# A change to a kernel

A Trainium2 kernel in raw Bass. Each change is traced through the code before it is run; then its result is given, and at the end why.

## The inputs

From the reference program:

~~~python
kernel_name = 'mk_adaln_d1_jaxref_r4_21b4d1'
~~~

The reference program's inputs, by name, type and shape:

~~~text
L0_attn_x: float32 [1, 4096, 512]
L0_attn_w_qkv: float32 [512, 1536]
L0_attn_w_out: float32 [512, 512]
L0_attn_ln_scale: float32 [32]
L0_attn_ln_bias: float32 [32]
L0_ffn_w_gate: float32 [512, 2048]
L0_ffn_w_up: float32 [512, 2048]
L0_ffn_w_down: float32 [2048, 512]
L0_c: float32 [1, 512]
L0_wmod: float32 [512, 3072]
~~~

## The kernel

This version passes the check below. Parts that the changes do not touch are left out, as marked.

~~~python
from contextlib import ExitStack
import numpy as np
import concourse.bass as bass
from concourse import mybir
# ... lines 5 to 13 stand in the diff
H = 16
D = E // H
INNER = 2048
KT = E // P
NB = N // P
CHUNK = 512
NCH = N // CHUNK
BPC = CHUNK // P
HPG = P // D
NG = H // HPG
EPS = 1e-5
START = 1
ROPE_BASE = 10000.0
def setup_phase(nc, keep, ins):
    with ExitStack() as ctx:
        sb = lambda name, shape, dt=F32: ctx.enter_context(nc.sbuf_tensor(name, shape, dt))
        sem = lambda name: ctx.enter_context(nc.semaphore(name))
        ident, gate_a, gate_b, cols = keep["ident"], keep["gate_a"], keep["gate_b"], keep["cols"]
        c_col = sb("c_col", [P, KT])
        silu_c = sb("silu_c", [P, KT])
        silu_wide = sb("silu_wide", [P, KT, P])
        wmod = sb("wmod", [P, KT, 6 * E])
        mod = sb("mod", [P, 6, E])
        gate_abs = sb("gate_abs", [P, 2, E])
        gate_neg = sb("gate_neg", [P, 2, E])
        gate_sign = sb("gate_sign", [P, 2, E])
        picked = sb("picked", [P, 4 * KT, P])
        mod_ps = [ctx.enter_context(nc.psum_tensor(f"mod_ps{s}", [P, E], F32)) for s in range(6)]
# ... lines 42 to 54 left out
        def _(sp):
            sp.dma_start(c_col[:, :], ins["c"].rearrange("o (k p) -> p (o k)", p=P), allow_slow_non_contiguous=True).then_inc(c_loaded, 16)
            for s in range(6):
                sp.dma_start(wmod[:, :, s * E:(s + 1) * E], wmod_v[:, :, s * E:(s + 1) * E]).then_inc(wmod_loaded[s], 16)
            for h in range(HPG):
                sp.dma_start(keep["qk_scale"][h * D:(h + 1) * D, :], ins["ln_scale"].unsqueeze(1)).then_inc(cols_loaded, 16)
                sp.dma_start(keep["qk_bias"][h * D:(h + 1) * D, :], ins["ln_bias"].unsqueeze(1)).then_inc(cols_loaded, 16)
# ... lines 62 to 80 left out
        def _(pe):
            pe.wait_ge(wide_done, 1)
            for s in range(6):
                pe.wait_ge(wmod_loaded[s], 16)
                for k in range(KT):
                    mm = pe.matmul(mod_ps[s][:, :], silu_wide[:, k, :], wmod[:, k, s * E:(s + 1) * E],
# ... lines 87 to 89 left out
        def _(dve):
# ... lines 91 to 98 left out
            steps = 0
# ... lines 100 to 110 left out
def projection_phase(nc, keep, ins, qk_scr, v_scr):
    with ExitStack() as ctx:
        sb = lambda name, shape, dt=F32: ctx.enter_context(nc.sbuf_tensor(name, shape, dt))
        pb = lambda name, shape: ctx.enter_context(nc.psum_tensor(name, shape, F32))
        sem = lambda name: ctx.enter_context(nc.semaphore(name))
        ident, cols, eps = keep["ident"], keep["cols"], keep["eps"]
# ... lines 117 to 120 left out
        x_in = [sb(f"x_in{i}", [P, E]) for i in range(2)]
# ... lines 122 to 126 left out
        xn = [sb(f"xn{i}", [P, E]) for i in range(2)]
        hT = [sb(f"hT{i}", [P, KT, P]) for i in range(2)]
# ... lines 129 to 148 left out
        x_loaded = [sem(f"x_loaded{i}") for i in range(2)]
# ... lines 150 to 154 left out
        xn_ready = sem("xn_ready")
        xT_ready = sem("xT_ready")
        hT_ready = sem("hT_ready")
# ... lines 158 to 170 left out
        turned = sem("turned")
# ... lines 172 to 177 left out
        x_v = ins["x"].rearrange("o (t p) e -> (o t) p e", p=P)
# ... lines 179 to 184 left out
        def steps(eng, step):
# ... lines 186 to 192 left out
        def wait(eng, s, value):
            if not isinstance(value, int) or value > 0:
                eng.wait_ge(s, value)
        def dmas(t, par):
            return (t - par) * 8
# ... lines 198 to 226 left out
        def _(pe):
            def step(s, par):
                if live(s + 1):
# ... lines 230 to 232 left out
                    for k in range(KT):
                        mm = pe.transpose(xT_ps[:, k, :], xn[1 - par][:, k * P:(k + 1) * P], ident[:, :])
                    mm.then_inc(xT_ready, 1)
                if live(s - 3):
# ... lines 237 to 239 left out
                    for c in range(QK // P):
                        mm = pe.transpose(qkT_ps[:, c * P:(c + 1) * P], qkn[:, c * HPG:(c + 1) * HPG, :], ident[:, :])
                    mm.then_inc(turned, 1)
                if live(s):
# ... lines 244 to 247 left out
                    for c in range(2):
                        for k in range(KT):
                            mm = pe.matmul(qk_ps[par][:, c * H:(c + 1) * H, :], hT[par][:, k, :],
# ... lines 251 to 253 left out
                    for k in range(KT):
                        mm = pe.matmul(v_ps[:, :], hT[par][:, k, :], wqkv[:, k, 2 * E:3 * E],
# ... lines 256 to 330 left out
        def _(act):
            def step(s, par):
                odd = 1 - par
                if live(s - 2):
# ... lines 335 to 337 left out
                    act.activation(csq[:, :, :], cent[par][:, :, :], ACT.Square).then_inc(csq_ready, 1)
                if live(s - 3):
                    t = s - 3
                    wait(act, turned, t + 1)
                    wait(act, round_ready, t)
                    wait(act, rest_ready, t)
                    act.activation(qkT[:, :], qkT_ps[:, :], ACT.Identity, bias=keep["qk_bias"][:, :],
                                   scale=keep["qk_scale"][:, :]).then_inc(qkT_ready, 1)
                if live(s - 1):
                    t = s - 1
                    wait(act, v_summed, t + 1)
                    wait(act, v_stored[odd], dmas(t, odd))
                    act.activation(v_out[odd][:, :], v_ps[:, :], ACT.Copy).then_inc(v_ready, 1)
                if live(s - 2):
                    t = s - 2
                    wait(act, hvar_ready, t + 1)
                    act.activation(hstd[:, :], hvar[:, :], ACT.Sqrt, bias=eps[:, :], scale=1.0 / D).then_inc(hstd_ready, 1)
                if live(s + 2):
                    t = s + 2
                    wait(act, xstat_done, t * 2 + 2)
                    act.activation(x_std[:, :], x_mv[:, 1:2], ACT.Sqrt, bias=eps[:, :]).then_inc(xstd_done, 1)
            steps(act, step)
        @block.gpsimd
        def _(pool):
            def step(s, par):
                odd = 1 - par
                if live(s - 1):
# ... lines 365 to 368 left out
                    pool.tensor_tensor(rot[:, :, :], rot_cos[:, :, :], rot_sin[:, :, :], ALU.add).then_inc(rot_ready, 1)
                if live(s - 3):
                    t = s - 3
                    wait(pool, round_ready, t + 1)
                    wait(pool, rest_stored[odd], dmas(t, odd))
                    pool.tensor_tensor(qk_rest[odd][:, :, :].rearrange("p c n -> p (c n)"), qkT[:, :],
                                       qk_round[odd][:, :, :].rearrange("p c n -> p (c n)").bitcast(F32),
                                       ALU.subtract).then_inc(rest_ready, 1)
                if live(s - 1):
                    t = s - 1
                    wait(pool, hmean_ready, t + 1)
                    wait(pool, qkn_ready, t - 1)
                    wait(pool, csq_ready, t - 1)
# ... lines 382 to 388 stand in the diff
        QBUF, SQBUF, POWBUF, LAG = 4, 3, 5, 3
        PAIR = 2
        HALVES = HPG // PAIR
        k_stack = sb("k_stack", [P, HPG, N], F32R)
        v_grp = sb("v_grp", [P, NB, P])
        q_stack = [sb(f"q_stack{i}", [P, HPG, CHUNK], F32R) for i in range(QBUF)]
        squares = [sb(f"squares{i}", [P, PAIR, CHUNK]) for i in range(SQBUF)]
        powers = [sb(f"powers{i}", [P, PAIR, CHUNK]) for i in range(POWBUF)]
# ... lines 397 to 402 stand in the diff
        k_loaded = [sem(f"k_loaded{c}") for c in range(NCH)]
        q_loaded = [sem(f"q_loaded{i}") for i in range(QBUF)]
        kv_free = sem("kv_free")
        q_free = sem("q_free")
# ... lines 407 to 409 left out
        masked_ready = sem("masked_ready")
        select_open = sem("select_open")
        powers_ready = sem("powers_ready")
        powers_used = sem("powers_used")
# ... lines 414 to 419 stand in the diff
        chunk_end = [max(u for u, x in enumerate(half_steps) if x[0] == j) for j in range(NCH)]
        last_use = {max(u for u, x in enumerate(half_steps) if x[1] == BPC * c + BPC - 1): c for c in range(NCH)}
        def first_query(u):
            j, i, _ = half_steps[u]
            return max(0, i - BPC * j) * P
        k_src = qk_scr[:, E:2 * E, :].rearrange("a (g h d) n -> a g d h n", g=NG, h=HPG)
# ... lines 426 to 431 stand in the diff
        block = ctx.enter_context(nc.Block())
        @block.sync
        def _(sp):
            with sp.Fori(0, NG) as g:
                for c in range(NCH):
                    sp.wait_ge(kv_free, g * NCH + (c + 1))
                    for a, part in enumerate(K_PARTS):
                        sp.dma_start(k_stack[a * D:(a + 1) * D, :, c * CHUNK:(c + 1) * CHUNK].bitcast(F32),
                                     k_src[part, g, :, :, c * CHUNK:(c + 1) * CHUNK]).then_inc(k_loaded[c], 16)
                    sp.dma_start(v_grp[:, c * BPC:(c + 1) * BPC, :],
                                 v_src[g, :, c * BPC:(c + 1) * BPC, :]).then_inc(k_loaded[c], 16)
                    sp.wait_ge(ones_ready, 1)
                    sp.wait_ge(q_free, g * NCH + (c + 1))
# ... lines 445 to 450 stand in the diff
            pe.sem_inc(kv_free, NCH)
            pe.sem_inc(q_free, QBUF)
            pe.wait_ge(ones_ready, 1)
            def scores(g, u):
                j, i, half = half_steps[u]
                n0 = first_query(u)
                if i == 0 and half == 0:
                    pe.wait_ge(q_loaded[j % QBUF], (g * (NCH // QBUF) + (j // QBUF + 1)) * (16 * len(Q_PARTS)))
                if i == BPC * j and half == 0:
                    pe.wait_ge(k_loaded[j], (g + 1) * (16 * KV_DMAS))
                pe.wait_ge(squares_ready, g * U + max(u - 1, 0) + START)
                for h in range(PAIR):
                    hh = half * PAIR + h
                    mm = pe.matmul(score_ps[u % 2][:, h, n0:], k_stack[:, hh, i * P:(i + 1) * P],
                                   q_stack[j % QBUF][:, hh, n0:], start=True, stop=True)
                mm.then_inc(scores_ready, 1)
            def weigh(g, st):
                j, i, _ = half_steps[HALVES * st]
                n0 = first_query(HALVES * st)
                first, last = i == 0, i == BPC * (j + 1) - 1
                if first:
                    pe.wait_ge(att_ready, g * NCH + max(j - 1, 0) + START)
                for half in range(HALVES):
                    u = HALVES * st + half
                    pe.wait_ge(powers_ready, g * U + (u + 1) + START)
                    for h in range(PAIR):
                        hh = half * PAIR + h
                        mm = pe.matmul(num_ps[j % 2][hh * D:(hh + 1) * D, n0:], v_grp[:, i, hh * D:(hh + 1) * D],
                                       powers[u % POWBUF][:, h, n0:], start=first, stop=last)
                if HALVES * st + 1 in last_use:
                    mm.then_inc(kv_free, 1)
                for half in range(HALVES):
                    u = HALVES * st + half
                    for h in range(PAIR):
                        hh = half * PAIR + h
                        mm = pe.matmul(den_ps[j % 2][hh * D:(hh + 1) * D, n0:], ones[:, :],
                                       powers[u % POWBUF][:, h, n0:], start=first, stop=last)
                        if h == 0 and u in chunk_end:
                            mm.then_inc(q_free, 1)
                    mm.then_inc(powers_used, 1)
            with pe.Fori(0, NG) as g:
# ... lines 492 to 498 left out
        def _(act):
            act.sem_inc(squares_ready, START)
            with act.Fori(0, NG) as g:
                for u in range(U):
                    n0 = first_query(u)
                    act.wait_ge(scores_ready, g * U + (u + 1))
                    act.wait_ge(powers_ready, g * U + max(u - SQBUF + 1, 0) + START)
                    act.activation(squares[u % SQBUF][:, :, n0:], score_ps[u % 2][:, :, n0:], ACT.Square).then_inc(squares_ready, 1)
        @block.gpsimd
        def _(pool):
            with pool.Fori(0, NG) as g:
                for n, u in enumerate(diagonals):
                    n0 = first_query(u)
                    pool.wait_ge(squares_ready, g * U + (u + 1) + START)
                    pool.sem_inc(select_open, 1)
                    corner = squares[u % SQBUF][:, :, n0:n0 + P]
                    pool.affine_select(out=corner, in_=corner, compare_op=ALU.is_ge, fill=0.0, base=0,
                                       pattern=[[0, PAIR], [1, P]], channel_multiplier=-1).then_inc(masked_ready, 1)
                    if u in chunk_end:
# ... lines 518 to 523 stand in the diff
        def _(dve):
            dve.sem_inc(powers_ready, START)
            dve.sem_inc(att_ready, START)
            dve.memset(ones[:, :], 1.0).then_inc(ones_ready, 1)
            def normalise(g, j):
                dve.wait_ge(powers_used, g * U + (chunk_end[j] + 1) + START)
                dve.reciprocal(inv_den[:, :], den_ps[j % 2][:, :]).then_inc(inverse_ready, 1)
                dve.wait_ge(inverse_ready, g * NCH + (j + 1))
                if j >= 2:
                    dve.wait_ge(att_stored[j % 2], (g * (NCH // 2) + j // 2) * 16)
                dve.tensor_tensor(att[j % 2][:, :], num_ps[j % 2][:, :], inv_den[:, :], ALU.mult).then_inc(att_ready, 1)
            with dve.Fori(0, NG) as g:
                for u in range(U):
                    j, i, half = half_steps[u]
                    n0 = first_query(u)
                    if u in diagonals:
                        dve.wait_ge(masked_ready, g * len(diagonals) + (diagonals.index(u) + 1))
                    else:
                        dve.wait_ge(squares_ready, g * U + (u + 1) + START)
                    dve.wait_ge(powers_used, g * U + max(u - POWBUF + 1, 0) + START)
                    sq = squares[u % SQBUF][:, :, n0:]
# ... lines 545 to 592 stand in the diff
        norm_open = sem("norm_open")
        std_ready = sem("std_ready")
# ... lines 595 to 600 stand in the diff
        hid_ready = sem("hid_ready")
        size_ready = sem("size_ready")
# ... lines 603 to 783 stand in the diff
    att_scr = nc.dram_tensor("att_scr", [E, N], F32).ap()
    with ExitStack() as ctx:
        sb = lambda name, shape: ctx.enter_context(nc.sbuf_tensor(name, shape, F32))
        keep = {
            "ident": sb("ident", [P, P]),
            "gate_a": sb("gate_a", [P, E]),
            "gate_b": sb("gate_b", [P, E]),
            "cols": sb("cols", [P, 4, KT]),
# ... lines 792 to 801 stand in the diff
    "ln_bias": "L0_attn_ln_bias", "w_gate": "L0_ffn_w_gate", "w_up": "L0_ffn_w_up", "w_down": "L0_ffn_w_down",
    "c": "L0_c", "wmod": "L0_wmod",
}
def rope_table():
    inv_freq = np.float32(1.0) / np.power(np.float32(ROPE_BASE), np.arange(0, D, 2, dtype=np.float32) / np.float32(D))
# ... lines 807 to 810 left out
def kernel(**inputs):
# ... lines 812 to 816 left out
    ins = {name[3:]: nc.dram_tensor(name, a.shape, mybir.dt.from_np(a.dtype), kind="ExternalInput").ap()
           for name, a in arrays.items()}
    out = nc.dram_tensor("out", (1, N, E), F32, kind="ExternalOutput").ap()
    adaln_kernel(nc, ins, out)
    r = _run(nc, [arrays], core_ids=[0])
    return r.results[0]["out"]
~~~

## The check

Each version is built for the chip and then run in the instruction-level simulator with its race detector on. The run must end, and the outputs must be finite and agree with the reference within bounds. A version can fail by a data race, a semaphore race, a deadlock, NaN or inf, wrong values, a read of memory that it has not written, or a refusal by the build. The simulator fills memory that was never written with NaN and refuses most reads of bytes that still belong to an earlier tile. The race detector takes semaphore waits and drains, with what follows from them, as order. Queue order serves between TensorE's matmuls and transposes, except in the row-tile case below; on another engine it does not order a compute instruction's write after an earlier compute instruction's read, whatever the distance. It also counts as data races, when nothing orders them, two engines on one PSUM bank and 32-partition quadrant, reads included; two matmuls from different row tiles of one tiling mode into one bank and quadrant; and two Pool instructions in which different Q7 cores both read or both write the same 16 partitions, the cores being counted from each operand's start partition. A wait on an engine's compute instruction covers its earlier compute instructions. Most reads of SBUF or PSUM bytes last written under another tensor's name are refused, padding included.

## Change 1, to the kernel above

~~~diff
--- before.py
+++ after.py
@@ -5,9 +5,12 @@
 F32 = mybir.dt.float32
 F32R = mybir.dt.float32r
 BF16 = mybir.dt.bfloat16
+F16 = mybir.dt.float16
+I32 = mybir.dt.int32
 ALU = mybir.AluOpType
 ACT = mybir.ActivationFunctionType
 AX = mybir.AxisListType
+RMAX = bass.bass_isa.ReduceOp.max
 P = 128
 N = 4096
 E = 512
@@ -382,7 +385,7 @@
                     pool.tensor_tensor(cent[odd][:, :, :], rot[:, :, :],
                                        hmean[:, :].unsqueeze(2).broadcast_to([P, QKH, D]), ALU.subtract).then_inc(cent_ready, 1)
             steps(pool, step)
-def attention_phase(nc, keep, qk_scr, v_scr, att_scr):
+def attention_phase(nc, keep, ins, qk_scr, v_scr, att_scr):
     with ExitStack() as ctx:
         sb = lambda name, shape, dt=F32: ctx.enter_context(nc.sbuf_tensor(name, shape, dt))
         sem = lambda name: ctx.enter_context(nc.semaphore(name))
@@ -397,6 +400,9 @@
         ones = sb("ones", [P, D])
         inv_den = sb("inv_den", [P, CHUNK])
         att = [sb(f"att{i}", [P, CHUNK]) for i in range(2)]
+        weights = [sb(f"weights{t}", [P, KT, E]) for t in range(3)]
+        quarter_max = sb("quarter_max", [P, 3, NG])
+        own_max = sb("own_max", [P, 6])
         score_ps = [ctx.enter_context(nc.psum_tensor(f"score_ps{i}", [P, PAIR, CHUNK], F32)) for i in range(2)]
         num_ps = [ctx.enter_context(nc.psum_tensor(f"num_ps{i}", [P, CHUNK], F32)) for i in range(2)]
         den_ps = [ctx.enter_context(nc.psum_tensor(f"den_ps{i}", [P, CHUNK], F32)) for i in range(2)]
@@ -414,6 +420,10 @@
         inverse_ready = sem("inverse_ready")
         att_ready = sem("att_ready")
         att_stored = [sem(f"att_stored{i}") for i in range(2)]
+        weights_loaded = [sem(f"weights_loaded{t}") for t in range(3)]
+        surveyed = sem("surveyed")
+        own_ready = sem("own_ready")
+        sizes_ready = sem("sizes_ready")
         half_steps = [(j, i, half) for j in range(NCH) for i in range(BPC * (j + 1)) for half in range(HALVES)]
         U = len(half_steps)
         diagonals = [u for u, (j, i, half) in enumerate(half_steps) if i >= BPC * j]
@@ -426,6 +436,9 @@
         q_src = qk_scr[:, 0:E, :].rearrange("a (g h d) n -> a g d h n", g=NG, h=HPG)
         v_src = v_scr.rearrange("(t p) (g e) -> g p t e", p=P, g=NG)
         att_dst = att_scr.rearrange("(g p) n -> g p n", g=NG)
+        quarters = [ins[w].rearrange("(k p) (g n) -> g p k n", p=P, g=NG) for w in ("w_gate", "w_up")]
+        quarters.append(ins["w_down"].rearrange("(g k p) n -> g p k n", p=P, g=NG))
+        SURVEY_AT = (120, 160, 200)
         Q_PARTS = (0, 0, 1, 1)
         K_PARTS = (0, 1, 0, 1)
         KV_DMAS = len(K_PARTS) + 1
@@ -445,6 +458,8 @@
                     for a, part in enumerate(Q_PARTS):
                         sp.dma_start(q_stack[c % QBUF][a * D:(a + 1) * D, :, :].bitcast(F32),
                                      q_src[part, g, :, :, c * CHUNK:(c + 1) * CHUNK]).then_inc(q_loaded[c % QBUF], 16)
+                for t in range(3):
+                    sp.dma_start(weights[t][:, :, :], quarters[t][g]).then_inc(weights_loaded[t], 16)
         @block.tensor
         def _(pe):
             pe.sem_inc(powers_used, START)
@@ -518,6 +533,8 @@
                         j = half_steps[u][0]
                         pool.wait_ge(att_ready, g * NCH + (j + 1) + START)
                         pool.dma_start(att_dst[g, :, j * CHUNK:(j + 1) * CHUNK], att[j % 2][:, :]).then_inc(att_stored[j % 2], 16)
+            pool.wait_ge(own_ready, 6)
+            pool.partition_all_reduce(keep["sizes"][:, :], own_max[:, :], channels=P, reduce_op=RMAX).then_inc(sizes_ready, 1)
             for i in range(2):
                 pool.wait_ge(att_stored[i], NG * NCH // 2 * 16)
         @block.vector
@@ -545,48 +562,75 @@
                     dve.tensor_tensor(powers[u % POWBUF][:, :, n0:], sq, sq, ALU.mult).then_inc(powers_ready, 1)
                     if u - LAG - 1 in chunk_end:
                         normalise(g, half_steps[u - LAG - 1][0])
+                    if u in SURVEY_AT:
+                        t = SURVEY_AT.index(u)
+                        dve.wait_ge(weights_loaded[t], (g + 1) * 16)
+                        dve.tensor_reduce(quarter_max[:, t, bass.ts(g, 1)], weights[t][:, :, :], axis=AX.XY, op=ALU.max,
+                                          apply_absolute_value=True).then_inc(surveyed, 1)
                 normalise(g, NCH - 1)
                 for i in range(2):
                     dve.wait_ge(att_stored[i], (g + 1) * (NCH // 2 * 16))
+            dve.wait_ge(surveyed, 3 * NG)
+            for t in range(3):
+                dve.tensor_reduce(own_max[:, t:t + 1], quarter_max[:, t, :], axis=AX.X, op=ALU.max).then_inc(own_ready, 1)
+            for t, src in ((3, keep["cols"][:, 3, :]), (4, keep["cols"][:, 2, :]), (5, keep["gate_b"][:, :])):
+                dve.tensor_reduce(own_max[:, t:t + 1], src, axis=AX.X, op=ALU.max, apply_absolute_value=True).then_inc(own_ready, 1)
 def mlp_phase(nc, keep, ins, att_scr, out):
     with ExitStack() as ctx:
         sb = lambda name, shape, dt=F32: ctx.enter_context(nc.sbuf_tensor(name, shape, dt))
         sem = lambda name: ctx.enter_context(nc.semaphore(name))
-        ident, cols, eps = keep["ident"], keep["cols"], keep["eps"]
+        ident, cols, eps, sizes = keep["ident"], keep["cols"], keep["eps"], keep["sizes"]
         PL = 4
         IC = INNER // (PL * P)
         KI = INNER // P
+        PARTS = 2
+        PRODUCTS = ((0, 0), (0, 1), (1, 0))
+        PPC = IC * PL
+        TINY = 2.0 ** -30
+        EXPONENT = 0x7F800000
         w_out = sb("w_out", [P, KT, E])
-        w_gate = sb("w_gate", [P, KT, INNER])
-        w_up = sb("w_up", [P, KT, INNER])
-        w_down = sb("w_down", [P, KI, E])
-        att = sb("att_in", [P, NG, CHUNK])
-        x_in = sb("xr_in", [P, BPC, E])
-        x_mid = sb("x_mid", [P, BPC, E])
+        w_gate = sb("w_gate", [P, PARTS, KT, IC, PL, P], F16)
+        w_up = sb("w_up", [P, PARTS, KT, IC, PL, P], F16)
+        w_down = sb("w_down", [P, PARTS, KI, E], F16)
+        staged = [sb(f"staged{i}", [P, KT, PL * P]) for i in range(2)]
+        feed = sb("feed", [P, NG * CHUNK])
+        att = feed[:, :].rearrange("p (g n) -> p g n", g=NG)
+        xn = feed[:, :].rearrange("p (b e) -> p b e", b=BPC)
+        x_mid = [sb(f"x_mid{i}", [P, BPC, E]) for i in range(2)]
         stats = sb("stats", [P, BPC, 6])
         mv = sb("mv", [P, BPC, 2])
         std = sb("std", [P, BPC])
         rstd = sb("rstd", [P, BPC])
-        xn = sb("xn_mid", [P, BPC, E])
-        hT = sb("hT_mid", [P, KT, CHUNK])
+        turned = sb("turned", [P, CHUNK])
+        hT = [sb(f"hT_mid{i}", [P, PARTS, KT, CHUNK], F16) for i in range(2)]
         silu = [sb(f"silu{i}", [P, CHUNK]) for i in range(2)]
         hid = sb("hid", [P, PL, CHUNK])
         size = sb("size", [P, PL, CHUNK])
         above1 = sb("above1", [P, 3, CHUNK], BF16)
         above2 = sb("above2", [P, 2, CHUNK], BF16)
         above3 = sb("above3", [P, CHUNK], BF16)
-        part = sb("part", [P, PL, CHUNK], BF16)
         score = sb("score", [P, PL, CHUNK], BF16)
-        kept = [sb(f"kept{i}", [P, PL, CHUNK]) for i in range(2)]
+        kept = sb("kept", [P, PARTS, PL, CHUNK], F16)
+        bound = sb("bound", [P, 4])
+        power = sb("power", [P, 4])
+        inverse = sb("inverse", [P, 4])
+        scale = sb("scale", [P, 4])
+        root = sb("root", [P, 2])
+        kept_scale = sb("kept_scale", [P, 1])
+        unscale = sb("unscale", [P, 3])
+        shift_b = sb("shift_b", [P, KT])
+        scale_b = sb("scale_b", [P, KT])
         ring = [ctx.enter_context(nc.psum_tensor(f"ring{i}", [P, E], F32)) for i in range(4)]
         y_ps = [ctx.enter_context(nc.psum_tensor(f"y_ps{i}", [P, E], F32)) for i in range(BPC)]
         w_out_loaded = sem("w_out_loaded")
-        w_in_loaded = sem("w_in_loaded")
-        w_down_loaded = sem("w_down_loaded")
         w_out_gated = sem("w_out_gated")
-        w_down_gated = sem("w_down_gated")
+        staged_loaded = [sem(f"staged_loaded{i}") for i in range(2)]
+        down_gated = sem("down_gated")
+        w_high = sem("w_high")
+        w_rest = sem("w_rest")
+        scale_step = sem("scale_step")
         att_loaded = sem("att_loaded")
-        x_loaded = sem("xr_loaded")
+        x_loaded = [sem(f"xr_loaded{i}") for i in range(2)]
         projected = sem("projected")
         mid_ready = sem("mid_ready")
         stat_step = sem("stat_step")
@@ -595,6 +639,8 @@
         rstd_ready = sem("rstd_ready")
         xn_ready = sem("xnm_ready")
         xT_ready = sem("xTm_ready")
+        turned_ready = sem("turned_ready")
+        high_ready = sem("high_ready")
         hT_ready = sem("hTm_ready")
         pair_ready = sem("pair_ready")
         silu_ready = sem("silu_ready")
@@ -603,181 +649,323 @@
         above_ready = sem("above_ready")
         part_ready = sem("part_ready")
         score_ready = sem("score_ready")
+        select_ready = sem("select_ready")
+        kept_high = sem("kept_high")
         kept_ready = sem("kept_ready")
-        kept_used = sem("kept_used")
+        down_done = sem("down_done")
         y_ready = sem("y_ready")
         out_ready = sem("out_ready")
-        out_stored = sem("out_stored")
+        out_stored = [sem(f"out_stored{i}") for i in range(2)]
         x_v = ins["x"].rearrange("o (c b p) e -> (o c) p b e", p=P, b=BPC)
         out_v = out.rearrange("o (c b p) e -> (o c) p b e", p=P, b=BPC)
         att_v = att_scr.rearrange("(g p) (c n) -> c p g n", p=P, n=CHUNK)
+        gate_v = ins["w_gate"].rearrange("(k p) (i n) -> i p k n", p=P, i=IC)
+        up_v = ins["w_up"].rearrange("(k p) (i n) -> i p k n", p=P, i=IC)
         down_v = ins["w_down"].rearrange("(i p a) e -> i p a e", p=P, a=PL)
-        gate_v = w_gate[:, :, :].rearrange("p k (i c a) -> p k i a c", c=P, a=PL)
-        up_v = w_up[:, :, :].rearrange("p k (i c a) -> p k i a c", c=P, a=PL)
+        STAGES = [("gate", 0), ("up", 0)]
+        for i in range(IC):
+            STAGES += ([("gate", i + 1), ("up", i + 1)] if i + 1 < IC else []) + [("down", i)]
+        SRC = {"gate": gate_v, "up": up_v, "down": down_v}
+        def staged_at(kind, i):
+            return STAGES.index((kind, i))
+        def chunks(eng, chunk):
+            chunk(0, 0)
+            with eng.Fori(0, (NCH - 2) // 2) as i:
+                for b in range(2):
+                    chunk(i * 2 + (1 + b), 1 - b)
+            chunk(NCH - 1, (NCH - 1) % 2)
+        def last(c):
+            return isinstance(c, int) and c == NCH - 1
+        def wait(eng, s, value):
+            if not isinstance(value, int) or value > 0:
+                eng.wait_ge(s, value)
+        def dmas(c, par):
+            return (c - par) * 8
         block = ctx.enter_context(nc.Block())
         @block.sync
         def _(sp):
+            def load(c, par):
+                wait(sp, out_stored[par], dmas(c, par))
+                sp.dma_start(x_mid[par][:, :, :], x_v[c]).then_inc(x_loaded[par], 16)
+                wait(sp, xT_ready, c * KT)
+                sp.dma_start(att, att_v[c]).then_inc(att_loaded, 16)
             sp.dma_start(w_out[:, :, :], ins["w_out"].rearrange("(k p) e -> p k e", p=P)).then_inc(w_out_loaded, 16)
-            with sp.Fori(0, NCH) as c:
-                sp.wait_ge(projected, c * BPC + START)
-                sp.dma_start(att[:, :, :], att_v[c]).then_inc(att_loaded, 16)
-                sp.wait_ge(mid_ready, c * BPC + START)
-                sp.dma_start(x_in[:, :, :], x_v[c]).then_inc(x_loaded, 16)
+            load(0, 0)
+            def chunk(c, par):
+                if not (isinstance(c, int) and c == 0):
+                    wait(sp, out_ready, c * BPC)
+                    sp.dma_start(out_v[c - 1], x_mid[1 - par][:, :, :]).then_inc(out_stored[1 - par], 16)
+                if not last(c):
+                    load(c + 1, 1 - par)
+            chunks(sp, chunk)
+            sp.wait_ge(out_ready, NCH * BPC)
+            sp.dma_start(out_v[NCH - 1], x_mid[(NCH - 1) % 2][:, :, :]).then_inc(out_stored[(NCH - 1) % 2], 16)
+            for par in range(2):
+                sp.wait_ge(out_stored[par], NCH // 2 * 16)
         @block.gpsimd
         def _(pool):
-            for k in range(KT):
-                pool.dma_start(w_gate[:, k, :], ins["w_gate"][k * P:(k + 1) * P, :]).then_inc(w_in_loaded, 16)
-                pool.dma_start(w_up[:, k, :], ins["w_up"][k * P:(k + 1) * P, :]).then_inc(w_in_loaded, 16)
-            for i in range(IC):
-                pool.dma_start(w_down[:, i * PL:(i + 1) * PL, :], down_v[i]).then_inc(w_down_loaded, 16)
-            with pool.Fori(0, NCH) as c:
-                pool.wait_ge(out_ready, c * BPC + BPC + START)
-                pool.dma_start(out_v[c], x_mid[:, :, :]).then_inc(out_stored, 16)
-            pool.wait_ge(out_stored, NCH * 16)
+            for n, (kind, i) in enumerate(STAGES):
+                if n >= 2:
+                    pool.wait_ge(w_high, n - 1)
+                    pool.wait_ge(w_rest, n - 1)
+                pool.dma_start(staged[n % 2][:, :, :], SRC[kind][i]).then_inc(staged_loaded[n % 2], 16)
         @block.tensor
         def _(pe):
-            for counted in (projected, kept_used, y_ready):
-                pe.sem_inc(counted, START)
-            pe.wait_ge(w_out_gated, 1)
             def project(c):
-                pe.wait_ge(att_loaded, (c + 1) * 16)
+                wait(pe, att_loaded, (c + 1) * 16)
                 for b in range(BPC):
-                    if b == 0:
-                        pe.wait_ge(hid_ready, c * (IC * PL) + START)
+                    if b % 2 == 0:
+                        wait(pe, hid_ready, (c - 1) * PPC + (2 * PL + 1 + b // 2))
                     for k in range(NG):
                         mm = pe.matmul(ring[b][:, :], att[:, k, b * P:(b + 1) * P], w_out[:, k, :],
                                        start=(k == 0), stop=(k == NG - 1))
                     mm.then_inc(projected, 1)
             def turn(c):
+                wait(pe, xn_ready, c * BPC + BPC)
                 for k in range(KT):
-                    pe.wait_ge(xn_ready, c * BPC + BPC)
+                    if k % 2 == 0:
+                        wait(pe, hid_ready, (c - 1) * PPC + (3 * PL + 1 + k // 2))
                     for b in range(BPC):
                         mm = pe.transpose(ring[k][:, b * P:(b + 1) * P], xn[:, b, k * P:(k + 1) * P], ident[:, :])
                     mm.then_inc(xT_ready, 1)
-            def gate_up(c, i):
-                for a in range(PL):
-                    n = i * PL + a
-                    pe.wait_ge(hid_ready, c * (IC * PL) + max(n - 1, 0) + START)
-                    if n < 2:
-                        pe.wait_ge(hT_ready, (c + 1) * KT)
-                    for w, bank in ((gate_v, ring[2 * (n % 2)]), (up_v, ring[2 * (n % 2) + 1])):
-                        for k in range(KT):
-                            mm = pe.matmul(bank[:, :], w[:, k, i, a, :], hT[:, k, :], start=(k == 0), stop=(k == KT - 1))
-                    mm.then_inc(pair_ready, 1)
+            def gate_up(c, par, n):
+                i, a = n // PL, n % PL
+                if isinstance(c, int) and c == 0 and a == 0:
+                    pe.wait_ge(w_rest, staged_at("up", i) + 1)
+                    pe.wait_ge(w_high, staged_at("up", i) + 1)
+                if n < 2:
+                    wait(pe, hT_ready, (c + 1) * KT)
+                    wait(pe, hid_ready, c * PPC + (n - 1))
+                elif n in (2 * PL + 2, 2 * PL + 3) and not last(c):
+                    wait(pe, mid_ready, (c + 1) * BPC + 2 * (n - 2 * PL - 1))
+                elif n in (3 * PL + 2, 3 * PL + 3) and not last(c):
+                    wait(pe, turned_ready, (c + 1) * KT + 2 * (n - 3 * PL - 1))
+                else:
+                    wait(pe, hid_ready, c * PPC + (n - 1))
+                for w, bank in ((w_gate, ring[2 * (n % 2)]), (w_up, ring[2 * (n % 2) + 1])):
+                    for k in range(KT):
+                        for m, (wp, hp) in enumerate(PRODUCTS):
+                            mm = pe.matmul(bank[:, :], w[:, wp, k, i, a, :], hT[par][:, hp, k, :],
+                                           start=(k == 0 and m == 0), stop=(k == KT - 1 and m == 2))
+                mm.then_inc(pair_ready, 1)
             def down(c, i):
-                pe.wait_ge(kept_ready, c * IC + (i + 1) + START)
+                if isinstance(c, int) and c == 0:
+                    pe.wait_ge(w_rest, staged_at("down", i) + 1)
+                    pe.wait_ge(w_high, staged_at("down", i) + 1)
+                wait(pe, kept_ready, c * IC + (i + 1))
                 if i == 0:
-                    pe.wait_ge(out_ready, c * BPC + START)
+                    wait(pe, out_ready, c * BPC)
                 for b in range(BPC):
                     for a in range(PL):
-                        mm = pe.matmul(y_ps[b][:, :], kept[i % 2][:, a, b * P:(b + 1) * P], w_down[:, i * PL + a, :],
-                                       start=(i == 0 and a == 0), stop=(i == IC - 1 and a == PL - 1))
-                    if i == IC - 1:
+                        for m, (kp, wp) in enumerate(PRODUCTS):
+                            mm = pe.matmul(y_ps[b][:, :], kept[:, kp, a, b * P:(b + 1) * P],
+                                           w_down[:, wp, i * PL + a, :], start=(i == 0 and a == 0 and m == 0),
+                                           stop=(i == IC - 1 and a == PL - 1 and m == 2))
+                    if b < BPC - 1:
+                        if i == IC - 1:
+                            mm.then_inc(y_ready, 1)
+                    elif i < IC - 1:
+                        mm.then_inc(down_done, 1)
+                    else:
                         mm.then_inc(y_ready, 1)
-                    elif b == BPC - 1:
-                        mm.then_inc(kept_used, 1)
-            with pe.Fori(0, NCH) as c:
-                project(c)
-                turn(c)
-                pe.wait_ge(w_in_loaded, 2 * KT * 16)
-                pe.wait_ge(w_down_gated, KI)
-                gate_up(c, 0)
-                for i in range(1, IC):
-                    gate_up(c, i)
-                    down(c, i - 1)
-                down(c, IC - 1)
+            pe.wait_ge(w_out_gated, 1)
+            project(0)
+            turn(0)
+            def chunk(c, par):
+                for i in range(IC):
+                    gate_up(c, par, i * PL)
+                    gate_up(c, par, i * PL + 1)
+                    if i > 0:
+                        down(c, i - 1)
+                    elif not (isinstance(c, int) and c == 0):
+                        down(c - 1, IC - 1)
+                    if i == 2 and not last(c):
+                        project(c + 1)
+                    if i == 3 and not last(c):
+                        turn(c + 1)
+                    gate_up(c, par, i * PL + 2)
+                    gate_up(c, par, i * PL + 3)
+            chunks(pe, chunk)
+            down(NCH - 1, IC - 1)
         @block.scalar
         def _(act):
-            with act.Fori(0, NCH) as c:
-                act.wait_ge(stat_step, c * (2 * BPC) + 2 * BPC)
+            def high(n):
+                kind, i = STAGES[n]
+                if kind == "down":
+                    act.wait_ge(down_gated, i + 1)
+                    act.activation(w_down[:, 0, i * PL:(i + 1) * PL, :], staged[n % 2][:, :, :], ACT.Copy).then_inc(w_high, 1)
+                    return
+                act.wait_ge(staged_loaded[n % 2], (n // 2 + 1) * 16)
+                act.wait_ge(scale_step, SCALE_STEPS)
+                w, which = (w_gate, 0) if kind == "gate" else (w_up, 1)
+                for k in range(KT):
+                    op = act.activation(w[:, 0, k, i, :, :], staged[n % 2][:, k, :].rearrange("p (c a) -> p a c", a=PL),
+                                        ACT.Identity, bias=0.0, scale=scale[:, which:which + 1])
+                op.then_inc(w_high, 1)
+            def deviation(c):
+                wait(act, stat_step, c * (2 * BPC) + 2 * BPC)
                 act.activation(std[:, :], mv[:, :, 1], ACT.Sqrt, bias=eps[:, :]).then_inc(std_ready, 1)
+            def absolute(c, m):
+                wait(act, hid_ready, c * PPC + (m + 1))
+                if m % PL == 0:
+                    wait(act, above_ready, (c * IC + m // PL) * 3)
+                act.activation(size[:, m % PL, :], hid[:, m % PL, :], ACT.Abs).then_inc(size_ready, 1)
+            SCALE_STEPS = 13
+            deviation(0)
+            high(0)
+            high(1)
+            def chunk(c, par):
                 for i in range(IC):
                     for a in range(PL):
                         n = i * PL + a
-                        act.wait_ge(pair_ready, c * (IC * PL) + (n + 1))
-                        act.wait_ge(hid_ready, c * (IC * PL) + max(n - 1, 0) + START)
-                        act.activation(silu[n % 2][:, :], ring[2 * (n % 2)][:, :], ACT.Silu).then_inc(silu_ready, 1)
-                        if n > 0:
-                            m = n - 1
-                            act.wait_ge(hid_ready, c * (IC * PL) + (m + 1) + START)
-                            if m % PL == 0:
-                                act.wait_ge(above_ready, (c * IC + m // PL) * 3 + START)
-                            act.activation(size[:, m % PL, :], hid[:, m % PL, :], ACT.Abs).then_inc(size_ready, 1)
-                m = IC * PL - 1
-                act.wait_ge(hid_ready, (c + 1) * (IC * PL) + START)
-                act.activation(size[:, m % PL, :], hid[:, m % PL, :], ACT.Abs).then_inc(size_ready, 1)
+                        if a == 2 and isinstance(c, int) and c == 0:
+                            for kind, ii in ([("gate", i + 1), ("up", i + 1)] if i + 1 < IC else []) + [("down", i)]:
+                                high(staged_at(kind, ii))
+                        if a == 2 and i == 2 and not last(c):
+                            deviation(c + 1)
+                        wait(act, pair_ready, c * PPC + (n + 1))
+                        wait(act, hid_ready, c * PPC + (n - 1))
+                        act.activation(silu[n % 2][:, :], ring[2 * (n % 2)][:, :], ACT.Silu,
+                                       scale=unscale[:, 0:1]).then_inc(silu_ready, 1)
+                        if a > 0:
+                            absolute(c, n - 1)
+                    absolute(c, i * PL + PL - 1)
+            chunks(act, chunk)
         @block.vector
         def _(dve):
-            for counted in (mid_ready, hid_ready, above_ready, kept_ready, out_ready):
-                dve.sem_inc(counted, START)
+            steps = [0]
+            def chained(op):
+                steps[0] += 1
+                op.then_inc(scale_step, 1)
+                dve.wait_ge(scale_step, steps[0])
             dve.wait_ge(w_out_loaded, 16)
             for k in range(KT):
                 op = dve.tensor_tensor(w_out[:, k, :], w_out[:, k, :], keep["gate_a"][:, :], ALU.mult)
             op.then_inc(w_out_gated, 1)
-            dve.wait_ge(w_down_loaded, IC * 16)
-            for k in range(KI):
-                dve.tensor_tensor(w_down[:, k, :], w_down[:, k, :], keep["gate_b"][:, :], ALU.mult).then_inc(w_down_gated, 1)
-            def norm(c):
-                dve.wait_ge(x_loaded, (c + 1) * 16)
+            ROOT_E = float(E) ** 0.5
+            chained(dve.tensor_copy(bound[:, 0:2], sizes[:, 0:2]))
+            chained(dve.tensor_tensor(bound[:, 2:3], sizes[:, 2:3], sizes[:, 5:6], ALU.mult))
+            chained(dve.tensor_tensor(bound[:, 3:4], sizes[:, 3:4], sizes[:, 4:5], ALU.add))
+            chained(dve.tensor_scalar(bound[:, 3:4], bound[:, 3:4], ROOT_E * 1.01, None, ALU.mult))
+            chained(dve.tensor_scalar(bound[:, :], bound[:, :], TINY, None, ALU.max))
+            chained(dve.tensor_scalar(power[:, :].bitcast(I32), bound[:, :].bitcast(I32), EXPONENT, None, ALU.bitwise_and))
+            chained(dve.reciprocal(inverse[:, :], power[:, :]))
+            chained(dve.tensor_scalar(scale[:, 0:4], inverse[:, 0:4], 2.0 ** 13, None, ALU.mult))
+            chained(dve.tensor_scalar(root[:, :], inverse[:, 0:2], inverse[:, 3:4], 2.0, ALU.mult, ALU.mult))
+            chained(dve.tensor_tensor(kept_scale[:, :], root[:, 0:1], root[:, 1:2], ALU.mult))
+            chained(dve.reciprocal(unscale[:, 2:3], kept_scale[:, :]))
+            chained(dve.tensor_scalar(unscale[:, 0:2], power[:, 0:2], power[:, 3:4], 2.0 ** -26, ALU.mult, ALU.mult))
+            chained(dve.tensor_scalar(unscale[:, 2:3], unscale[:, 2:3], power[:, 2:3], 2.0 ** -13, ALU.mult, ALU.mult))
+            dve.tensor_scalar(unscale[:, 1:2], unscale[:, 1:2], kept_scale[:, :], None, ALU.mult).then_inc(scale_step, 1)
+            dve.tensor_scalar(shift_b[:, :], cols[:, 2, :], scale[:, 3:4], None, ALU.mult).then_inc(scale_step, 1)
+            dve.tensor_scalar(scale_b[:, :], cols[:, 3, :], scale[:, 3:4], None, ALU.mult).then_inc(scale_step, 1)
+            steps[0] += 3
+            def rest(n):
+                kind, i = STAGES[n]
+                dve.wait_ge(staged_loaded[n % 2], (n // 2 + 1) * 16)
+                if kind == "down":
+                    for a in range(PL):
+                        op = dve.scalar_tensor_tensor(out=staged[n % 2][:, a, :], in0=staged[n % 2][:, a, :], scalar=scale[:, 2:3],
+                                                      in1=keep["gate_b"][:, :], op0=ALU.mult, op1=ALU.mult)
+                    op.then_inc(down_gated, 1)
+                    dve.wait_ge(w_high, n + 1)
+                    dve.tensor_tensor(w_down[:, 1, i * PL:(i + 1) * PL, :], staged[n % 2][:, :, :],
+                                      w_down[:, 0, i * PL:(i + 1) * PL, :], ALU.subtract).then_inc(w_rest, 1)
+                    return
+                w, which = (w_gate, 0) if kind == "gate" else (w_up, 1)
+                dve.wait_ge(w_high, n + 1)
+                for k in range(KT):
+                    op = dve.scalar_tensor_tensor(out=w[:, 1, k, i, :, :], in0=staged[n % 2][:, k, :].rearrange("p (c a) -> p a c", a=PL),
+                                                  scalar=scale[:, which:which + 1], in1=w[:, 0, k, i, :, :],
+                                                  op0=ALU.mult, op1=ALU.subtract)
+                op.then_inc(w_rest, 1)
+            def norm(c, par):
+                wait(dve, x_loaded[par], dmas(c, par) + 16)
                 for b in range(BPC):
-                    dve.wait_ge(projected, c * BPC + (b + 1) + START)
-                    dve.tensor_tensor(x_mid[:, b, :], ring[b][:, :], x_in[:, b, :], ALU.add).then_inc(mid_ready, 1)
-                    dve.wait_ge(mid_ready, c * BPC + (b + 1) + START)
-                    dve.bn_stats(stats[:, b, :], x_mid[:, b, :]).then_inc(stat_step, 1)
-                dve.wait_ge(stat_step, c * (2 * BPC) + BPC)
+                    wait(dve, projected, c * BPC + (b + 1))
+                    dve.tensor_tensor(x_mid[par][:, b, :], ring[b][:, :], x_mid[par][:, b, :], ALU.add).then_inc(mid_ready, 1)
+                    wait(dve, mid_ready, c * BPC + (b + 1))
+                    dve.bn_stats(stats[:, b, :], x_mid[par][:, b, :]).then_inc(stat_step, 1)
+                wait(dve, stat_step, c * (2 * BPC) + BPC)
                 dve.sem_inc(norm_open, 1)
                 for b in range(BPC):
                     dve.bn_aggr(mv[:, b, :], stats[:, b, :]).then_inc(stat_step, 1)
-                dve.wait_ge(std_ready, c + 1)
+                wait(dve, std_ready, c + 1)
                 dve.reciprocal(rstd[:, :], std[:, :]).then_inc(rstd_ready, 1)
-                dve.wait_ge(rstd_ready, c + 1)
+                wait(dve, rstd_ready, c + 1)
                 for b in range(BPC):
-                    dve.tensor_scalar(xn[:, b, :], x_mid[:, b, :], mv[:, b, 0:1], rstd[:, b:b + 1],
+                    dve.tensor_scalar(xn[:, b, :], x_mid[par][:, b, :], mv[:, b, 0:1], rstd[:, b:b + 1],
                                       ALU.subtract, ALU.mult).then_inc(xn_ready, 1)
+            def modulate(c, par):
                 for k in range(KT):
-                    dve.wait_ge(xT_ready, c * KT + (k + 1))
-                    dve.tensor_scalar(hT[:, k, :], ring[k][:, :], cols[:, 3, k:k + 1], cols[:, 2, k:k + 1],
-                                      ALU.mult, ALU.add).then_inc(hT_ready, 1)
-            def hidden(c, i):
-                dve.wait_ge(kept_ready, c * IC + i + START)
-                for a in range(PL):
-                    n = i * PL + a
-                    dve.wait_ge(silu_ready, c * (IC * PL) + (n + 1))
-                    dve.tensor_tensor(hid[:, a, :], ring[2 * (n % 2) + 1][:, :], silu[n % 2][:, :], ALU.mult).then_inc(hid_ready, 1)
+                    wait(dve, xT_ready, c * KT + (k + 1))
+                    wait(dve, hT_ready, c * KT + k)
+                    dve.tensor_scalar(turned[:, :], ring[k][:, :], scale_b[:, k:k + 1], shift_b[:, k:k + 1],
+                                      ALU.mult, ALU.add).then_inc(turned_ready, 1)
+                    wait(dve, turned_ready, c * KT + (k + 1))
+                    dve.tensor_copy(hT[par][:, 0, k, :], turned[:, :]).then_inc(high_ready, 1)
+                    wait(dve, high_ready, c * KT + (k + 1))
+                    dve.tensor_tensor(hT[par][:, 1, k, :], turned[:, :], hT[par][:, 0, k, :], ALU.subtract).then_inc(hT_ready, 1)
+            def hidden(c, n):
+                if n % PL == 0:
+                    wait(dve, kept_ready, c * IC + n // PL)
+                wait(dve, silu_ready, c * PPC + (n + 1))
+                dve.scalar_tensor_tensor(out=hid[:, n % PL, :], in0=ring[2 * (n % 2) + 1][:, :], scalar=unscale[:, 1:2],
+                                         in1=silu[n % 2][:, :], op0=ALU.mult, op1=ALU.mult).then_inc(hid_ready, 1)
             def sparsify(c, i):
                 s = c * IC + i
-                dve.wait_ge(size_ready, s * PL + PL)
+                wait(dve, size_ready, s * PL + PL)
                 dve.tensor_tensor(above1[:, :, :], size[:, 0:3, :], size[:, 1:4, :], ALU.is_ge).then_inc(above_ready, 1)
                 dve.tensor_tensor(above2[:, :, :], size[:, 0:2, :], size[:, 2:4, :], ALU.is_ge).then_inc(above_ready, 1)
                 dve.tensor_tensor(above3[:, :], size[:, 0, :], size[:, 3, :], ALU.is_ge).then_inc(above_ready, 1)
-                dve.wait_ge(above_ready, s * 3 + 3 + START)
-                dve.tensor_tensor(part[:, 0, :], above1[:, 0, :], above2[:, 0, :], ALU.add).then_inc(part_ready, 1)
-                dve.tensor_tensor(part[:, 1, :], above1[:, 1, :], above2[:, 1, :], ALU.add).then_inc(part_ready, 1)
-                dve.tensor_tensor(part[:, 2, :], above1[:, 2, :], above2[:, 0, :], ALU.subtract).then_inc(part_ready, 1)
-                dve.tensor_tensor(part[:, 3, :], above1[:, 2, :], above2[:, 1, :], ALU.add).then_inc(part_ready, 1)
-                dve.wait_ge(part_ready, s * 4 + 4)
-                dve.tensor_tensor(score[:, 0, :], part[:, 0, :], above3[:, :], ALU.add).then_inc(score_ready, 1)
-                dve.tensor_tensor(score[:, 1, :], part[:, 1, :], above1[:, 0, :], ALU.subtract).then_inc(score_ready, 1)
-                dve.tensor_tensor(score[:, 2, :], part[:, 2, :], above1[:, 1, :], ALU.subtract).then_inc(score_ready, 1)
-                dve.tensor_tensor(score[:, 3, :], part[:, 3, :], above3[:, :], ALU.add).then_inc(score_ready, 1)
-                dve.wait_ge(score_ready, s * 4 + 4)
-                if i >= 2:
-                    dve.wait_ge(kept_used, c * (IC - 1) + (i - 1) + START)
+                wait(dve, above_ready, s * 3 + 3)
+                dve.tensor_tensor(score[:, 0:2, :], above1[:, 0:2, :], above2[:, 0:2, :], ALU.add).then_inc(part_ready, 1)
+                dve.tensor_tensor(score[:, 2, :], above1[:, 2, :], above2[:, 0, :], ALU.subtract).then_inc(part_ready, 1)
+                dve.tensor_tensor(score[:, 3, :], above1[:, 2, :], above2[:, 1, :], ALU.add).then_inc(part_ready, 1)
+                wait(dve, part_ready, s * 3 + 3)
+                dve.tensor_tensor(score[:, 0, :], score[:, 0, :], above3[:, :], ALU.add).then_inc(score_ready, 1)
+                dve.tensor_tensor(score[:, 1:3, :], score[:, 1:3, :], above1[:, 0:2, :], ALU.subtract).then_inc(score_ready, 1)
+                dve.tensor_tensor(score[:, 3, :], score[:, 3, :], above3[:, :], ALU.add).then_inc(score_ready, 1)
+                wait(dve, score_ready, s * 3 + 3)
+                for a, (test, least) in enumerate(((ALU.is_ge, 2.0), (ALU.is_ge, 1.0), (ALU.is_ge, 0.0), (ALU.is_le, 1.0))):
+                    dve.scalar_tensor_tensor(out=hid[:, a, :], in0=score[:, a, :], scalar=least,
+                                             in1=hid[:, a, :], op0=test, op1=ALU.mult).then_inc(select_ready, 1)
+                wait(dve, select_ready, s * PL + PL)
+                if i > 0:
+                    wait(dve, down_done, c * (IC - 1) + i)
                 else:
-                    dve.wait_ge(y_ready, c * BPC + START)
-                for a, (test, bound) in enumerate(((ALU.is_ge, 2.0), (ALU.is_ge, 1.0), (ALU.is_ge, 0.0), (ALU.is_le, 1.0))):
-                    op = dve.scalar_tensor_tensor(out=kept[i % 2][:, a, :], in0=score[:, a, :], scalar=bound,
-                                                  in1=hid[:, a, :], op0=test, op1=ALU.mult)
-                op.then_inc(kept_ready, 1)
-            with dve.Fori(0, NCH) as c:
-                norm(c)
+                    wait(dve, y_ready, c * BPC)
+                dve.tensor_copy(kept[:, 0, :, :], hid[:, :, :]).then_inc(kept_high, 1)
+                wait(dve, kept_high, s + 1)
+                dve.tensor_tensor(kept[:, 1, :, :], hid[:, :, :], kept[:, 0, :, :], ALU.subtract).then_inc(kept_ready, 1)
+            def add(c, par):
+                for b in range(BPC):
+                    wait(dve, y_ready, c * BPC + (b + 1))
+                    dve.scalar_tensor_tensor(out=x_mid[par][:, b, :], in0=y_ps[b][:, :], scalar=unscale[:, 2:3],
+                                             in1=x_mid[par][:, b, :], op0=ALU.mult, op1=ALU.add).then_inc(out_ready, 1)
+            norm(0, 0)
+            rest(0)
+            dve.wait_ge(scale_step, steps[0])
+            modulate(0, 0)
+            rest(1)
+            def chunk(c, par):
                 for i in range(IC):
-                    hidden(c, i)
+                    hidden(c, i * PL)
+                    hidden(c, i * PL + 1)
+                    if isinstance(c, int) and c == 0:
+                        for kind, ii in ([("gate", i + 1), ("up", i + 1)] if i + 1 < IC else []) + [("down", i)]:
+                            rest(staged_at(kind, ii))
+                    elif i == 0:
+                        add(c - 1, 1 - par)
+                    if i == 2 and not last(c):
+                        norm(c + 1, 1 - par)
+                    if i == 3 and not last(c):
+                        modulate(c + 1, 1 - par)
+                    hidden(c, i * PL + 2)
+                    hidden(c, i * PL + 3)
                     sparsify(c, i)
-                for b in range(BPC):
-                    dve.wait_ge(y_ready, c * BPC + (b + 1) + START)
-                    dve.tensor_tensor(x_mid[:, b, :], x_mid[:, b, :], y_ps[b][:, :], ALU.add).then_inc(out_ready, 1)
-                dve.wait_ge(out_stored, (c + 1) * 16)
+            chunks(dve, chunk)
+            add(NCH - 1, (NCH - 1) % 2)
 def adaln_kernel(nc, ins, out):
     qk_scr = nc.dram_tensor("qk_scr", [2, 2 * E, N], F32).ap()
     v_scr = nc.dram_tensor("v_scr", [N, E], F32).ap()
@@ -792,10 +980,11 @@
             "qk_scale": sb("qk_scale", [P, 1]),
             "qk_bias": sb("qk_bias", [P, 1]),
             "eps": sb("eps", [P, 1]),
+            "sizes": sb("sizes", [P, 6]),
         }
         setup_phase(nc, keep, ins)
         projection_phase(nc, keep, ins, qk_scr, v_scr)
-        attention_phase(nc, keep, qk_scr, v_scr, att_scr)
+        attention_phase(nc, keep, ins, qk_scr, v_scr, att_scr)
         mlp_phase(nc, keep, ins, att_scr, out)
 _INS = {
     "x": "L0_attn_x", "w_qkv": "L0_attn_w_qkv", "w_out": "L0_attn_w_out", "ln_scale": "L0_attn_ln_scale",
~~~

### Trace

1. Hunks, in order.
 - Header: F16, I32 and RMAX.
 - `attention_phase`: receives `ins`, and gains `weights[0..2]`, `quarter_max`, `own_max`, semaphores `weights_loaded`, `surveyed`, `own_ready`, `sizes_ready`, three SP loads per group, a DVE survey at u = 120, 160, 200, and a Pool `partition_all_reduce` into `keep["sizes"]`.
 - `mlp_phase` buffers: weights and activations become fp16 pairs. `staged`, `feed` (shared by `att` and `xn`), double `x_mid` and `hT`, one `kept`, scale columns.
 - `mlp_phase` queues: chunk c+1's projection and norm are interleaved into chunk c on SP, Pool, PE, ACT and DVE.
 - `adaln_kernel`: new `sizes` [P, 6], and `ins` passed on.

2. Space in the MLP phase, bytes per partition.
 - w_out 8192; three fp16 weights 98304; staged 16384; feed 8192; x_mid 16384. Subtotal 147456.
 - stats, mv, std, rstd 160; turned 2048; hT 16384; silu 4096; hid and size 16384. Subtotal 186528.
 - above1..3 6144; score 4096; kept 8192; small columns 120. Subtotal 205080.
 - keep: 512+2048+2048+64+12+24 = 4708. Total 209788.
 - The Trainium skill's SBUF page gives 224 − 16, about 208 KiB. Spare is about 3,000; padding about twenty small tensors to 32 bytes costs well under 1 KiB. It fits.
 - Attention totals about 183084. MLP PSUM is 4 ring + 4 y_ps = 8 banks.

3. Can the survey deadlock? SP issues group g's weights after c = 7, needing `q_free` ≥ 8g+8. PE preloads 4, so chunk 3 must be finished, whose last half step is u = 79. DVE first blocks at u = 120, so PE already has those powers. No cycle.

4. Can group g+1's load overwrite `weights[t]` under the survey? Its c = 7 wait needs every `kv_free` of group g. The last follows `pe.wait_ge(powers_ready, g * U + (u + 1) + START)` at u = 287, a DVE instruction after u = 200. Ordered. `surveyed` reaches 3·4 = 12 before `quarter_max` is read, all four columns written. The quarters tile each weight as [128, 4, 512].

5. Is `sizes` complete? Six DVE reductions raise `own_ready` to 6, then Pool reduces over SBUF, legal for that engine. Nobody waits on `sizes_ready`; the MLP read sits in a later Block. Setup's ident and gates cross phases by Block ends too, but the Block's closing code is not printed, so a little risk stays here.

6. Scale chain. Chained operations count copy 1, product 2, sum 3, root 4, max 5, and 6, reciprocal 7, scale 8, root 9, kept_scale 10, reciprocal 11, unscale 12 and 13. `SCALE_STEPS = 13` matches. Steps 14 to 16 touch `unscale[:, 1:2]`, `shift_b`, `scale_b`; DVE waits 16 before `modulate`. ACT uses `unscale[:, 0:1]`, finished at 12.

7. Do values fit fp16? Scaled weights and h stay below 2^14. By Cauchy, gate ≤ √512·wmax·hbound, so scaled hid is at most 4·(22.6·4)² ≈ 32768, under 65504. The factors cancel: `unscale[2]` = p2·2^-13/kept_scale, and `unscale[1]` carries kept_scale. The dropped low·low product is near 2^-22 relative.

8. Staging. STAGES is g0 u0 g1 u1 d0 g2 u2 d1 g3 u3 d2 d3. Pool's load n waits both counters ≥ n−1, so stage n−2 is consumed and one DMA per semaphore is in flight. ACT `high` and DVE `rest` walk the same order. For d0, DVE gates in place, `down_gated` 1 lets ACT copy, and `w_high` 5 lets DVE subtract. ACT reaches `high(2)` after silu 1, which pair 1 satisfies, and absolute 0, which hidden 0 satisfies.

9. Suspicion: `down(c - 1, IC - 1)` in chunk 1 has a loop-valued c, so it skips the `w_rest` and `w_high` waits for d3. It still waits `kept_ready` ≥ 4, issued by DVE in `sparsify(0, 3)` after `rest(11)`, which itself waited `w_high` ≥ 12. Both writers are covered.

10. Ring banks.
 - project(c+1) follows pairs 8 and 9. It waits hid 16c+9 for ring 0, 1 and 16c+10 for ring 2, 3.
 - Pairs 10, 11 wait `mid_ready` 4(c+1)+2 and +4, so the adds have read.
 - turn(c+1) waits 16c+13 and +14; pairs 14, 15 wait `turned_ready` +2 and +4.
 - Pair 0 of the next chunk waits 16(c+1)−1, pair 1 waits 16(c+1). For c = 0 pair 0, `hT_ready` 4 covers the first turn.
 - Silu reads precede hid, so ACT reads are covered.

11. `feed`. xn writes follow `projected` for all four blocks. The next att load waits `xT_ready` c·4, all transposes done. Both names are views of one tensor, so the foreign-name check is not met.

12. `x_mid`. Load c waits (c−par)·8: c = 2 gives 16, one store; c = 7, par 1 gives 48, three. SP stores c−1 at `out_ready` 4c, raised by `add(c-1)` at i = 0, while project(c+1) needs the load only at i = 2. No cycle. Last: both `out_stored` reach 64.

13. `kept`, now single. At i > 0 the write waits `down_done` 3c+i, which is down(c, i−1); at i = 0, `y_ready` 4c. PE issues that down after pairs 4i and 4i+1, whose hidden calls precede `sparsify(c, i)`. PE down(c,0) waits `out_ready` 4c, from i = 0, one iteration before.

14. Same-engine hazards on DVE. `turned` rewrite waits `hT_ready`. `hid` rewrite waits `kept_ready`; its in-place select follows `size_ready`, so ACT has read. `score` and `above` are ordered by part, score and select waits of 3, 3, 4 per step. `mv`, `rstd` and x_mid reads by xn are ordered through `xn_ready`, turn and `xT_ready`. hT[1−par] writes follow `xT_ready`, behind chunk c−1's matmuls on PE. `size` rewrites wait `above_ready` 3s.

15. Layout and selection. Column n = c·PL+a of group i matches down row (i p a). Scores 0 to 3 keep the former formulas term by term. fp16 operands pair only with fp16; project and transpose stay fp32.

16. Weighing: no fault was found. The riskiest access is chunk 1's read of the last down quarter, closed by `wait(pe, kept_ready, c * IC + (i + 1))`. What remains is the unprinted Block end before `sizes` is read, operand acceptance by the builder, and a narrow but sufficient space margin. The forecast is a pass.

Verdict before the run: it passes the check (chance of passing: 80 in 100).

### Result

The version passed the check.

## Why change 1 passed

A near version failed with a data race:

~~~text
PsumBankConflict: PSUM bank conflict (core 0): PE WRITE(ring0) and the earlier Activation READ(ring0) both use PSUM bank 0, partitions 0-31, and nothing orders them: the earlier instruction is Activation instruction #1389 and engine PE is only synchronized with Activation instructions through #1388.
Prior Instruction I-11131 : ACT Activation wait:S[hid_ready]>=13 out=[dt.float32@silu0_set:[[512, 128], [1, 512]]] in=[dt.float32@ring0_set:[[512, 128], [1, 512]], 0, dt.float32@unscale_set:[[3, 128], [1, 1]], 0] func=ActivationFunctionType.Silu  update:S[silu_ready]++1
[cut]
~~~

From that version to this one:

~~~diff
--- before.py
+++ after.py
@@ -736,4 +736,5 @@
                 if n < 2:
                     wait(pe, hT_ready, (c + 1) * KT)
+                    wait(pe, hid_ready, c * PPC + (n - 1))
                 elif n in (2 * PL + 2, 2 * PL + 3) and not last(c):
                     wait(pe, mid_ready, (c + 1) * BPC + 2 * (n - 2 * PL - 1))
~~~

The tightest place is the chunk boundary in the `ring` banks. Pair 14 (n = 14) puts its gate half in `ring0`; PE then starts the next chunk's pair 0 in the same bank. Between them ACT's Silu reads `ring0` and DVE's `hidden` reads `ring1`.

For n < 2, `wait(pe, hT_ready, (c + 1) * KT)` is not enough. DVE issues `modulate(c + 1, 1 - par)` at i == 3 before `hidden(c, i * PL + 2)`, so `hT_ready` 8 can arrive before Silu 14 has read. The kept line `wait(pe, hid_ready, c * PPC + (n - 1))` gives 15 for chunk 1, pair 0. The fifteenth increment is hidden 14, which waited `silu_ready` 15. Pair 1 waits 16, hidden 15.

The near version lacks exactly that line. Its message names PE writing `ring0` after an Activation read into `silu0` that waited `hid_ready` >= 13, which is n = 14 of chunk 0. The PE instruction is not printed, so chunk 1's pair 0 is likely. The deciding rule, two engines on one bank and quadrant with nothing ordering them, is in the message and agrees with the Trainium skill's PSUM page.

The trace in hindsight. The forecast was right. One slip has no bearing on the result: step 1 lists Pool among the queues that interleave chunk c+1 in `mlp_phase`, but Pool there now only loads the staged weights. Step 10 decided it: "Pair 0 of the next chunk waits 16(c+1)−1, pair 1 waits 16(c+1)" is the order that the near version lost. Step 16 ranked another access, chunk 1's last down quarter, as riskiest. Steps 5 and 16 rested on the unprinted end of each Block, step 2 on a guess at padding, and step 16 also on operand acceptance by the builder; the pass settles these for the build and the simulator. A chip run is not run.

To carry over. When work for the next chunk is interleaved into a PSUM bank rotation, check at the chunk boundary that the wait before a bank's reuse follows the last readers of that bank, since a wait on the new operands can be met before those reads finish.
